# A change to a kernel

A Trainium2 kernel in Tile for eight cores. Each change is traced through the code before it is run; then its result is given, and at the end why.

## The inputs

From the reference program:

~~~python
kernel_name = 'mk_seq_postln_d1_jaxref_r8_812c93'
~~~

The reference program's inputs, by name, type and shape, before any split over the cores:

~~~text
L0_attn_hidden_states: bfloat16 [4, 256, 256]
L0_attn_W_in: bfloat16 [10304, 256]
L0_attn_conv_w: bfloat16 [6144, 4]
L0_attn_conv_b: bfloat16 [6144]
L0_attn_dt_bias: bfloat16 [64]
L0_attn_A_log: bfloat16 [64]
L0_attn_D: bfloat16 [64]
L0_attn_norm_weight: bfloat16 [4096]
L0_attn_W_out: bfloat16 [256, 4096]
L0_ffn_sim_matrix: bfloat16 [256, 32]
L0_ffn_gates: bfloat16 [32]
L0_ffn_w_q: bfloat16 [32, 64, 256]
L0_ffn_w_k: bfloat16 [32, 64, 256]
L0_ffn_w_v: bfloat16 [32, 64, 256]
L0_ffn_o_weights: bfloat16 [32, 64, 256]
~~~

## The kernel

This version passes the check below.

~~~python
import numpy as np
import ml_dtypes
import concourse.bass as bass
import concourse.tile as tile
from concourse import mybir
F32 = mybir.dt.float32
BF16 = mybir.dt.bfloat16
AF = mybir.ActivationFunctionType
OP = mybir.AluOpType
GROUPS = [list(range(8))]
def input_shard_spec():
    eight = ("core_a", "core_b", "hbm")
    return {
        "L0_attn_dt_bias": (eight,),
        "L0_attn_A_log": (eight,),
        "L0_attn_D": (eight,),
        "L0_attn_norm_weight": (eight,),
        "L0_attn_W_out": (None, eight),
    }
def _pack(c):
    off, cols, n = {}, [], 0
    for k, v in c.items():
        off[k] = (n, n + v.shape[1])
        n += v.shape[1]
        cols.append(v)
    return np.concatenate(cols, 1).astype(np.float32), off
def _constants():
    p = np.arange(128)
    side, part, head = (p // 32) % 2, (p // 8) % 4, p % 8
    c = {}
    c["m1"] = -(part >= 1).astype(np.float32)[:, None]
    c["m2"] = -(part == 2).astype(np.float32)[:, None]
    c["rs"] = (side == 0).astype(np.float32)[:, None]
    c["rb"] = -(side == 1).astype(np.float32)[:, None]
    c["s1"] = (side == 1).astype(np.float32)[:, None]
    lm = np.zeros((128, 8), np.float32)
    for h in range(8):
        lm[:, h] = (head == h) & (part < 3)
        if h >= 2:
            lm[:, h] -= (head == h - 2) & (part < 3)
    c["lmf"] = lm
    hl = np.zeros((128, 4), np.float32)
    hl[p, p % 4] = 1.0
    c["hl"] = hl
    j = np.arange(32)
    thr = np.zeros((128, 32), np.float32)
    thr[:32] = np.where(j[None, :] < j[:, None], -2.0e-38, 0.0)
    c["thr"] = thr
    c["id"] = np.eye(128, dtype=np.float32)
    cb = {}
    cb["id"] = np.eye(128, dtype=np.float32)
    m = np.where(p[None, :] < p[:, None], -3.0e38, 0.0).astype(np.float32)
    cb["lm"] = lm
    cb["rep8"] = (p[:, None] == np.arange(64)[None, :] % 8).astype(np.float32)
    cb["rep"] = (p[:, None] == p[None, :] // 4).astype(np.float32)
    cb["id64"] = (p[:, None] % 64 == np.arange(64)[None, :]).astype(np.float32)
    cb["id32"] = (p[:, None] % 32 == np.arange(32)[None, :]).astype(np.float32)
    cb["msk"] = m
    return _pack(c), _pack(cb)
def kernel(tc, ins, outs):
    nc = tc.nc
    x = ins["L0_attn_hidden_states"]
    w_in = ins["L0_attn_W_in"]
    out = outs[0]
    (ft, foff), (bt, boff) = _constants()
    fdram = nc.inline_tensor(ft, name="ftab")
    bdram = nc.inline_tensor(bt.astype(ml_dtypes.bfloat16), name="btab")
    from contextlib import ExitStack
    with ExitStack() as st:
        cp = st.enter_context(tc.tile_pool(name="cp", bufs=1))
        wk = st.enter_context(tc.tile_pool(name="wk", bufs=2))
        ps = st.enter_context(tc.tile_pool(name="ps", bufs=4, space=bass.MemoryType.PSUM))
        pd = st.enter_context(tc.tile_pool(name="pd", bufs=2, space=bass.MemoryType.PSUM))
        E = mybir.EngineType
        st.enter_context(tc.manual_schedule(engines={E.PE, E.Activation, E.DVE, E.Pool, E.SP}))
        def bank(dt=F32):
            return ps.tile([128, 512 if dt == F32 else 1024], dt, name="bank", tag="bank")
        wt = cp.tile([128, 2, 1280], BF16, name="wt")
        xt = cp.tile([128, 2, 1024], BF16, name="xt")
        wot = cp.tile([128, 4, 256], BF16, name="wot")
        fct = cp.tile([128, ft.shape[1]], F32, name="fct")
        bct = cp.tile([128, bt.shape[1]], BF16, name="bct")
        hv = cp.tile([128, 2], BF16, name="hv")
        convw = cp.tile([128, 6, 4], BF16, name="convw")
        rows = cp.tile([10, 128], BF16, name="rows")
        dv = cp.tile([128, 4], BF16, name="dv")
        wv = cp.tile([128, 16, 256], BF16, name="wv")
        wo = cp.tile([128, 16, 256], BF16, name="wo")
        xown = cp.tile([128, 256], BF16, name="xown")
        sim = cp.tile([128, 2, 32], BF16, name="sim")
        gts = cp.tile([32, 32], BF16, name="gts")
        cw = ins["L0_attn_conv_w"]
        cb = ins["L0_attn_conv_b"]
        xf = x[:, :, :].rearrange("b l d -> (b l) d")
        wdr = cp.tile([8, 256], BF16, name="wdr")
        nc.scalar.preload_act_table_set("natural_log_exp_and_others")
        nc.scalar.dma_start(out=bct[:], in_=bdram[:, :])
        nc.sync.dma_start_transpose(out=xt[:, :, 0:512], in_=xf[0:512, :])
        for j, k in enumerate(("L0_attn_dt_bias", "L0_attn_A_log")):
            nc.gpsimd.dma_start(out=hv[:, j:j + 1], in_=ins[k][:].unsqueeze(0).to_broadcast([16, 8]).unsqueeze(2))
        nc.gpsimd.dma_start(out=fct[:], in_=fdram[:, :])
        pid = nc.partition_id()
        nc.scalar.dma_start(out=wdr[:], in_=w_in[bass.ds(pid * 8 + 10240, 8), :])
        nc.sync.dma_start_transpose(out=wt[:, :, 0:512], in_=w_in[bass.ds(pid * 512 + 4096, 512), :])
        nc.sync.dma_start_transpose(out=xt[:, :, 512:1024], in_=xf[512:1024, :])
        nc.sync.dma_start_transpose(out=wt[:, :, 512:640], in_=w_in[bass.ds(pid * 128 + 8192, 128), :])
        nc.sync.dma_start_transpose(out=wt[:, :, 640:768], in_=w_in[bass.ds(pid * 128 + 9216, 128), :])
        nc.sync.dma_start_transpose(out=wt[:, :, 768:1280], in_=w_in[bass.ds(pid * 512, 512), :])
        nc.sync.dma_start_transpose(out=wot[:], in_=ins["L0_attn_W_out"][:, :])
        nc.gpsimd.dma_start(out=convw[:, 0:4, :], in_=cw[bass.ds(pid * 512, 512), :].rearrange("(i p) k -> p i k", p=128))
        nc.gpsimd.dma_start(out=convw[:, 4, :], in_=cw[bass.ds(pid * 128 + 4096, 128), :])
        for j in range(2):
            nc.gpsimd.dma_start(out=convw[64 * j:64 * j + 64, 5, :], in_=cw[bass.ds(pid * 128 + 5184 - 64 * j, 64), :])
        nc.sync.dma_start(out=rows[0:4, :], in_=cb[bass.ds(pid * 512, 512)].rearrange("(i p) -> i p", p=128))
        nc.sync.dma_start(out=rows[4:5, :], in_=cb[bass.ds(pid * 128 + 4096, 128)].unsqueeze(0))
        nc.sync.dma_start(out=rows[5:6, :], in_=cb[bass.ds(pid * 128 + 5120, 128)].unsqueeze(0))
        nc.sync.dma_start(out=rows[6:10, :], in_=ins["L0_attn_norm_weight"][:].rearrange("(i p) -> i p", p=128))
        for j in range(2):
            nc.sync.dma_start(out=dv[64 * j:64 * j + 64, :],
                              in_=ins["L0_attn_D"][:].rearrange("(i j) -> j i", j=2)[j:j + 1, :].to_broadcast([64, 4]))
        nc.sync.dma_start(out=xown[:], in_=xf[bass.ds(pid * 128, 128), :])
        nc.sync.dma_start(out=sim[:], in_=ins["L0_ffn_sim_matrix"][:, :].rearrange("(k c) e -> c k e", c=128))
        nc.sync.dma_start(out=gts[:], in_=ins["L0_ffn_gates"][:].unsqueeze(0).to_broadcast([32, 32]))
        nc.sync.dma_start(out=wv[:].rearrange("p a c -> p (a c)"), in_=ins["L0_ffn_w_v"][:, :, :].rearrange("e (l k) c -> (e l) (k c)", l=4))
        nc.sync.dma_start(out=wo[:].rearrange("p a c -> p (a c)"), in_=ins["L0_ffn_o_weights"][:, :, :].rearrange("e (l k) c -> (e l) (k c)", l=4))
        def F(k):
            a, b = foff[k]
            return fct[:, a:b]
        def B(k):
            a, b = boff[k]
            return bct[:, a:b]
        idb = B("id")
        warm = cp.tile([128, 512], BF16, name="warm")
        nc.vector.memset(warm[:], 0.0)
        def heat(n):
            pwm = bank()
            for _ in range(n):
                nc.tensor.matmul(pwm[:], lhsT=warm[:, 0:128], rhs=warm[:], start=True, stop=True, skip_group_check=True)
        heat(9)
        onesb = cp.tile([128, 128], BF16, name="onesb")
        nc.vector.memset(onesb[:], 1.0)
        onesf = cp.tile([128, 128], F32, name="onesf")
        nc.vector.memset(onesf[:], 1.0)
        keep = cp.tile([128, 2, 256], F32, name="keep")
        nc.vector.memset(keep[:], 1.0)
        nc.vector.memset(keep[:, 1, 0:1], 0.0)
        eps = cp.tile([128, 1], F32, name="eps")
        nc.vector.memset(eps[:], 1e-5)
        pads = cp.tile([128, 6, 4, 260], BF16, name="pads")
        nc.vector.memset(pads[:, :, :, 0:3], 0.0)
        zz = cp.tile([128, 60], BF16, name="zz")
        nc.vector.memset(zz[:], 0.0)
        wve = cp.tile([128, 8, 32], BF16, name="wve")
        nc.vector.memset(wve[:], 0.0)
        hcol = cp.tile([128, 2], F32, name="hcol")
        nc.vector.tensor_copy(hcol[:, 0:1], hv[:, 0:1])
        nega = cp.tile([128, 1], F32, name="nega")
        nc.scalar.activation(nega[:], hv[:, 1:2], AF.Exp)
        nc.vector.tensor_scalar(hcol[:, 1:2], nega[:], -1.0, None, OP.mult)
        wdt = cp.tile([128, 2, 8, 8], BF16, name="wdt")
        pwd = bank()
        for k in range(2):
            nc.tensor.matmul(pwd[:, 64 * k:64 * k + 64], lhsT=wdr[:, 128 * k:128 * k + 128], rhs=B("rep8")[0:8, :], start=True, stop=True)
        nc.vector.tensor_copy(wdt[:].rearrange("p k a h -> p (k a h)"), pwd[:, 0:128])
        dt = cp.tile([128, 2, 256], F32, name="dt")
        csr = cp.tile([128, 2, 256], BF16, name="csr")
        rr = cp.tile([128, 2, 256], BF16, name="rr")
        ls = cp.tile([128, 2, 256], BF16, name="ls")
        ll = cp.tile([128, 2, 8, 256], BF16, name="ll")
        dtf = dt[:].rearrange("p a l -> p (a l)")
        def dtz():
            zb = bank()
            for p in range(2):
                for k in range(2):
                    for b in range(2):
                        nc.tensor.matmul(zb[64 * b:64 * b + 64, 256 * p:256 * p + 256], lhsT=wdt[:, k].rearrange("p a h -> p (a h)"),
                                         rhs=xt[:, k, 256 * (2 * p + b):256 * (2 * p + b) + 256],
                                         start=(p == 0 and k == 0), stop=(k == 1),
                                         tile_position=(0, 64 * b), skip_group_check=True)
            za = cp.tile([128, 512], F32, name="za")
            nc.scalar.activation(za[:], zb[:], AF.Abs, bias=hcol[:, 0:1])
            nc.scalar.activation(za[:], za[:], AF.Exp, scale=-1.0)
            nc.scalar.activation(za[:], za[:], AF.Ln, bias=1.0)
            nc.vector.tensor_scalar(dtf, zb[:], hcol[:, 0:1], 0.0, OP.add, OP.max)
            return za
        def chain(za):
            nc.vector.tensor_tensor(dtf, dtf, za[:], OP.add)
            cs = cp.tile([128, 512], F32, name="cs")
            nc.vector.tensor_scalar(cs[:], dtf, hcol[:, 1:2], -100.0, OP.mult, OP.max)
            yield
            cc_ = cp.tile([128, 512], F32, name="cc")
            nc.vector.tensor_tensor_scan(cc_[:], keep[:].rearrange("p a l -> p (a l)"), cs[:], 0.0, OP.mult, OP.add)
            hi = cp.tile([128, 512], BF16, name="hi")
            nc.vector.tensor_copy(hi[:], cc_[:])
            yield
            r1 = cp.tile([128, 512], F32, name="r1")
            nc.vector.scalar_tensor_tensor(r1[:], hi[:], F("m1"), cc_[:], OP.mult, OP.add)
            md = cp.tile([128, 512], BF16, name="md")
            nc.vector.tensor_copy(md[:], r1[:])
            yield
            c2 = csr[:].rearrange("p a l -> p (a l)")
            nc.vector.scalar_tensor_tensor(c2, md[:], F("m2"), r1[:], OP.mult, OP.add)
            nc.vector.tensor_scalar(ls[:].rearrange("p a l -> p (a l)"), c2, F("s1"), F("rs"), OP.mult, OP.add)
            nc.vector.tensor_scalar(rr[:].rearrange("p a l -> p (a l)"), c2, F("rs"), F("rb"), OP.mult, OP.add)
            yield
        def lstack(eng, p, h0, h1):
            n = h1 - h0
            if eng is nc.vector:
                for h in range(h0, h1):
                    eng.tensor_scalar(ll[:, p, h, :], ls[:, p, :], F("lmf")[:, h:h + 1], None, OP.mult)
                return
            eng.tensor_tensor(ll[:, p, h0:h1, :], ls[:, p, :].unsqueeze(1).to_broadcast([128, n, 256]),
                              B("lm")[:, h0:h1].unsqueeze(2).to_broadcast([128, n, 256]), OP.mult)
        xbc = cp.tile([128, 6, 1024], BF16, name="xbc")
        gate = cp.tile([128, 4, 1024], BF16, name="gate")
        def evict_pad(pp, i, half, eng):
            o = pads[:, i, 2 * half:2 * half + 2, 3:259]
            s = pp[:].rearrange("p (b l) -> p b l", b=2)
            if eng == "act":
                nc.scalar.copy(o, s)
            else:
                nc.vector.tensor_copy(o, s)
        def proj_into(o, c0, half):
            for k in range(2):
                nc.tensor.matmul(o, lhsT=wt[:, k, c0:c0 + 128], rhs=xt[:, k, 512 * half:512 * half + 512],
                                 start=(k == 0), stop=(k == 1))
        def proj_bc(i, half, eng):
            pp = bank()
            for k in range(2):
                for r in range(2):
                    c0 = 128 * i + 64 * (r if i == 4 else 1 - r)
                    nc.tensor.matmul(pp[64 * r:64 * r + 64, :], lhsT=wt[:, k, c0:c0 + 64],
                                     rhs=xt[:, k, 512 * half:512 * half + 512], start=(k == 0), stop=(k == 1),
                                     tile_position=(0, 64 * r), skip_group_check=True)
            evict_pad(pp, i, half, eng)
        def proj_x(i, half, eng):
            pp = bank()
            for k in range(2):
                for r in range(4):
                    c0 = 128 * r + 32 * ((i + r) % 4)
                    nc.tensor.matmul(pp[32 * r:32 * r + 32, :], lhsT=wt[:, k, c0:c0 + 32],
                                     rhs=xt[:, k, 512 * half:512 * half + 512], start=(k == 0), stop=(k == 1),
                                     tile_position=(0, 32 * r), skip_group_check=True)
            evict_pad(pp, i, half, eng)
        def conv_bc(half, t):
            for k in range(4):
                for v in range(2):
                    for r in range(2):
                        c = (r + v) % 2
                        nc.tensor.matmul(t[r][64 * c:64 * c + 64, :].rearrange("p (b l) -> p b l", b=2),
                                         lhsT=dgb[64 * r:64 * r + 64, v, k, :],
                                         rhs=pads[64 * r:64 * r + 64, 4 + v, 2 * half:2 * half + 2, k:k + 256],
                                         start=(k == 0), stop=(k == 3), tile_position=(64 * r, 64 * c),
                                         skip_group_check=True)
        def silu_bc(half, t):
            for r in range(2):
                for v in range(2):
                    c = (r + v) % 2
                    q = slice(64 * c, 64 * c + 64)
                    nc.scalar.activation(xbc[q, 4 + v, 512 * half:512 * half + 512], t[r][q, :], AF.Silu, bias=cols[q, 4 + v:5 + v])
        def conv_x(half, t):
            for k in range(4):
                for i in range(4):
                    for r in range(4):
                        c = (i + r) % 4
                        nc.tensor.matmul(t[r][32 * c:32 * c + 32, :].rearrange("p (b l) -> p b l", b=2),
                                         lhsT=dg[32 * r:32 * r + 32, 4 * i + k, :],
                                         rhs=pads[32 * r:32 * r + 32, i, 2 * half:2 * half + 2, k:k + 256],
                                         start=(k == 0), stop=(k == 3), tile_position=(32 * r, 32 * c),
                                         skip_group_check=True)
        def silu(i, half, pc):
            nc.scalar.activation(xbc[:, i, 512 * half:512 * half + 512], pc, AF.Silu, bias=cols[:, i:i + 1])
        def gates(i):
            t = pd.tile([128, 2, 512], F32, name="gt", tag="d")
            for half in range(2):
                proj_into(t[:, half, :], 768 + 128 * i, half)
            nc.scalar.activation(gate[:, i, :].rearrange("p (a l) -> p a l", a=2), t[:], AF.Silu)
        ed = cp.tile([128, 2, 8, 2, 384], BF16, name="ed")
        dtiles = {}
        def decay(p, h):
            decay_mm(p, h)
            decay_exp(p, h)
        def decay2(p, h):
            for q in (h, h + 1):
                decay_mm(p, q)
            for q in (h, h + 1):
                decay_exp(p, q)
        def decay_mm(p, h):
            if h < 2:
                t = pd.tile([128, 2, 512], F32, name="dt2", tag="d")
                dtiles[p, h] = t
                for b in range(2):
                    nc.tensor.matmul(t[:, b].rearrange("p (j l) -> p j l", j=2)[:, :, 0:128], lhsT=idb,
                                     rhs=B("msk").unsqueeze(1).to_broadcast([128, 2, 128]),
                                     start=True, stop=False, skip_group_check=True)
            t = dtiles[p, h % 2]
            for s in range(2):
                for b in range(2):
                    r = slice(64 * b, 64 * b + 64)
                    o = t[:, b, 0:256] if s == 0 else t[:, b, 256:384]
                    nc.tensor.matmul(o, lhsT=ll[r, p, h, 128 * s:128 * s + 128], rhs=rr[r, p, 128 * s:256],
                                     start=False, stop=True, skip_group_check=True, tile_position=(64 * b, 0))
        def decay_exp(p, h):
            nc.scalar.activation(ed[:, p, h], dtiles[p, h % 2][:, :, 0:384], AF.Exp)
        sc = cp.tile([128, 4, 384], BF16, name="sc")
        def scores(b, eng):
            pscr = bank()
            t0 = 256 * b
            nc.tensor.matmul(pscr[:, 0:256], lhsT=xbc[:, 4, t0:t0 + 128], rhs=xbc[:, 5, t0:t0 + 256], start=True, stop=True)
            nc.tensor.matmul(pscr[:, 256:384], lhsT=xbc[:, 4, t0 + 128:t0 + 256], rhs=xbc[:, 5, t0 + 128:t0 + 256], start=True, stop=True)
            eng.tensor_copy(sc[:, b, :], pscr[:, 0:384])
        dtt = cp.tile([128, 8, 8], F32, name="dtt")
        def dt_t(p):
            pt = bank()
            for j in range(2):
                nc.tensor.transpose(pt[:, 128 * j:128 * j + 128], dt[:, p, 128 * j:128 * j + 128], F("id"))
            nc.vector.tensor_copy(dtt[:, 4 * p:4 * p + 4, :].rearrange("s (b j) h -> s j b h", b=2),
                                  pt[:, 0:256].rearrange("s (j b r) -> s j b r", j=2, b=2)[:, :, :, 0:8])
        xdt = cp.tile([128, 8, 512], BF16, name="xdt")
        def xtr(i, half):
            pt = bank(BF16)
            for t in range(4):
                tt = 4 * half + t
                nc.tensor.transpose(pt[:, 128 * t:128 * t + 128], xbc[:, i, 128 * tt:128 * tt + 128], idb)
            nc.vector.tensor_tensor(
                xdt[:, 4 * half:4 * half + 4, 128 * i:128 * i + 128].rearrange("p t (h q) -> p t h q", h=2),
                pt[:, 0:512].rearrange("p (t h q) -> p t h q", t=4, h=2),
                dtt[:, 4 * half:4 * half + 4, 2 * i:2 * i + 2].unsqueeze(3).to_broadcast([128, 4, 2, 64]), OP.mult)
        def mmul(p, h, eng=None):
            (eng or nc.vector).tensor_tensor(ed[:, p, h], ed[:, p, h], sc[:, 2 * p:2 * p + 2, :], OP.mult)
        g = cp.tile([128, 4, 1024], BF16, name="g")
        g2 = cp.tile([128, 4, 1024], BF16, name="g2")
        part = cp.tile([128, 8, 256], BF16, name="part")
        def ymm(*units):
            pys = [bank() for _ in units]
            for (i, half, eng), py in zip(units, pys):
                for j in range(2):
                    nc.tensor.matmul(py[64 * j:64 * j + 64, :], lhsT=diagD[:, i, 64 * j:64 * j + 64],
                                     rhs=xbc[:, i, 512 * half:512 * half + 512],
                                     start=True, stop=False, skip_group_check=True, tile_position=(0, 64 * j))
            for (i, half, eng), py in zip(units, pys):
                for bb in range(2):
                    for st_ in range(2):
                        for j in range(2):
                            h = 2 * i + j
                            rhs = ed[:, half, h, bb, 0:256] if st_ == 0 else ed[:, half, h, bb, 256:384]
                            c0 = 256 * bb + 128 * st_
                            nc.tensor.matmul(py[64 * j:64 * j + 64, c0:256 * bb + 256],
                                             lhsT=xdt[:, 2 * (2 * half + bb) + st_, 64 * h:64 * h + 64], rhs=rhs,
                                             start=False, stop=(bb == 1 and st_ == 1), skip_group_check=True,
                                             tile_position=(0, 64 * j))
            for (i, half, eng), py in zip(units, pys):
                n = 256 if eng == "split" else 512
                for c0 in range(0, 512, n):
                    sl = slice(512 * half + c0, 512 * half + c0 + n)
                    nc.vector.tensor_tensor(g[:, i, sl], py[:, c0:c0 + n], gate[:, i, sl], OP.mult)
                    if eng == "pool":
                        nc.gpsimd.tensor_tensor(g2[:, i, sl], g[:, i, sl], g[:, i, sl], OP.mult)
                    else:
                        nc.scalar.activation(g2[:, i, sl], g[:, i, sl], AF.Square)
        def rms_mm(pss, half, i0, i1):
            for t in range(4):
                for i in range(i0, i1):
                    q = 512 * half + 128 * t
                    nc.tensor.matmul(pss[:, t:t + 1], lhsT=g2[:, i, q:q + 128], rhs=onesb[:, 0:1], start=(t == 0 and i == 0),
                                     stop=(i == 3), skip_group_check=True)
        def rms_rs(pss):
            rs = wk.tile([128, 4], F32, name="rs")
            nc.scalar.activation(rs[:], pss[:, 0:4], AF.Ln, scale=1.0 / 512, bias=eps[:])
            nc.scalar.activation(rs[:], rs[:], AF.Exp, scale=-0.5)
            return rs
        def oproj(po, half, i):
            for t in range(4):
                q = 512 * half + 128 * t
                nc.tensor.matmul(po(t), lhsT=g[:, i, q:q + 128], rhs=wot[:, i, :],
                                 start=(i == 0 and t % 2 == 0), stop=(i == 3), skip_group_check=True)
        def evict_act(po, half, rs, ts):
            for t in ts:
                nc.scalar.activation(part[:, 4 * half + t, :], po(t), AF.Copy, scale=rs[:, t:t + 1])
        def evict_dve(po, half, rs, ts):
            for t in ts:
                nc.vector.tensor_scalar(part[:, 4 * half + t, :], po(t), rs[:, t:t + 1], None, OP.mult)
        cols = cp.tile([128, 10], F32, name="cols")
        dcol = cp.tile([128, 4], F32, name="dcol")
        cwp = cp.tile([128, 16], F32, name="cwp")
        dg = cp.tile([128, 16, 32], BF16, name="dg")
        dgb = cp.tile([128, 2, 4, 64], BF16, name="dgb")
        diagD = cp.tile([128, 4, 128], BF16, name="diagD")
        proj_x(0, 0, "act")
        proj_x(1, 0, "act")
        proj_x(2, 0, "act")
        za = dtz()
        proj_x(3, 0, "dve")
        pw_ = bank()
        for i in range(4):
            for r in range(4):
                b = (i + r) % 4
                nc.tensor.matmul(pw_[32 * r:32 * r + 32, 4 * i:4 * i + 4], lhsT=idb[:, 32 * b:32 * b + 32], rhs=convw[:, r, :],
                                 start=True, stop=True, tile_position=(0, 32 * r), skip_group_check=True)
        nc.vector.tensor_copy(cwp[:], pw_[:, 0:16])
        nc.gpsimd.tensor_tensor(dg[:], B("id32").unsqueeze(1).to_broadcast([128, 16, 32]),
                                cwp[:].unsqueeze(2).to_broadcast([128, 16, 32]), OP.mult)
        nc.gpsimd.tensor_tensor(dgb[:], B("id64").unsqueeze(1).unsqueeze(1).to_broadcast([128, 2, 4, 64]),
                                convw[:, 4:6, :].unsqueeze(3).to_broadcast([128, 2, 4, 64]), OP.mult)
        for i in range(4):
            proj_x(i, 1, "dve")
        d0 = [pd.tile([128, 2, 512], F32, name="cx", tag="d") for _ in range(2)]
        conv_x(0, [d0[r // 2][:, r % 2, :] for r in range(4)])
        prow = bank(BF16)
        nc.tensor.transpose(prow[:, 0:10], rows[:], idb[0:10, 0:10])
        nc.vector.tensor_copy(cols[:], prow[:, 0:10])
        nc.vector.tensor_copy(dcol[:], dv[:])
        for r in range(4):
            silu(r, 0, d0[r // 2][:, r % 2, :])
        steps = chain(za)
        for i, half in ((4, 0), (5, 0), (4, 1), (5, 1)):
            proj_bc(i, half, "dve")
            next(steps)
        for p in range(2):
            lstack(nc.gpsimd, p, 0, 8)
        recv = cp.tile([128, 8, 256], BF16, name="recv")
        with tc.collective(replica_groups=GROUPS, shared_outs=[recv[:]], sems=1) as cc:
            t1 = [bank() for _ in range(4)]
            conv_x(1, [t[:] for t in t1])
            for r in range(4):
                silu(r, 1, t1[r][:])
            tb = [pd.tile([128, 2, 512], F32, name="cb", tag="d") for _ in range(2)]
            for half in range(2):
                conv_bc(half, [tb[half][:, 0, :], tb[half][:, 1, :]])
                silu_bc(half, [tb[half][:, 0, :], tb[half][:, 1, :]])
            dt_t(0)
            dt_t(1)
            for i in range(4):
                xtr(i, 0)
            scores(0, nc.vector)
            scores(1, nc.vector)
            gates(0)
            xtr(0, 1)
            xtr(1, 1)
            gates(1)
            xtr(2, 1)
            xtr(3, 1)
            scores(2, nc.vector)
            scores(3, nc.vector)
            gates(2)
            gates(3)
            for i in range(4):
                nc.vector.tensor_scalar(diagD[:, i, :], idb, dcol[:, i:i + 1], None, OP.mult)
            for i in range(4):
                nc.vector.tensor_scalar(wot[:, i, :], wot[:, i, :], cols[:, 6 + i:7 + i], None, OP.mult)
            nc.scalar.preload_act_table_set("natural_log_exp_and_others")
            po, pss, rs = [None, None], [None, None], [None, None]
            def po_of(half):
                return lambda t: po[half][t // 2][:, 256 * (t % 2):256 * (t % 2) + 256]
            def start_oproj(half):
                po[half] = (bank(), bank())
            def finish(half):
                rs[half] = rms_rs(pss[half])
                evict_act(po_of(half), half, rs[half], (0, 1))
                evict_dve(po_of(half), half, rs[half], (2, 3))
            for j in range(8):
                half, i = j // 4, j % 4
                decay2(half, 2 * i)
                mmul(half, 2 * i)
                mmul(half, 2 * i + 1)
                if j >= 1:
                    h1, i1 = (j - 1) // 4, (j - 1) % 4
                    ymm((i1, h1, "act" if j == 7 else "pool"))
                if j >= 2:
                    h2, i2 = (j - 2) // 4, (j - 2) % 4
                    if i2 == 0:
                        start_oproj(h2)
                    oproj(po_of(h2), h2, i2)
                    if j == 5:
                        pss[0] = bank()
                        rms_mm(pss[0], 0, 0, 4)
                        finish(0)
            ymm((3, 1, "split"))
            oproj(po_of(1), 1, 2)
            pss[1] = bank()
            rms_mm(pss[1], 1, 0, 3)
            oproj(po_of(1), 1, 3)
            rms_mm(pss[1], 1, 3, 4)
            finish(1)
            inc = cc.remote_dma_broadcast_einops(recv[:], part[:], remote_sem=cc.sems[0], rearrange="R p S f -> S p R f")
            cc.wait_inc(cc.sems[0], inc, acquire=[recv[:]])
        simf = cp.tile([128, 2, 33], F32, name="simf")
        simsq = cp.tile([128, 2, 32], F32, name="simsq")
        nc.vector.tensor_tensor(simsq[:], sim[:], sim[:], OP.mult)
        psn = bank()
        for k in range(2):
            nc.tensor.matmul(psn[:, 0:32], lhsT=onesf[:], rhs=simsq[:, k, :], start=(k == 0), stop=(k == 1))
        invn = cp.tile([128, 32], F32, name="invn")
        nc.scalar.activation(invn[:], psn[:, 0:32], AF.Ln)
        nc.scalar.activation(invn[:], invn[:], AF.Exp, scale=-0.5)
        nc.vector.tensor_tensor(simf[:, :, 0:32], sim[:], invn[:].unsqueeze(1).to_broadcast([128, 2, 32]), OP.mult)
        sig = cp.tile([32, 32], F32, name="sig")
        nc.vector.tensor_scalar(sig[:], gts[:], -80.0, None, OP.max)
        nc.scalar.activation(sig[:], sig[:], AF.Exp, scale=-1.0)
        nc.vector.tensor_scalar(sig[:], sig[:], 1.0, None, OP.add)
        nc.vector.reciprocal(sig[:], sig[:])
        def rstd_of(src, between=None):
            stt = wk.tile([128, 6], F32, name="stt")
            nc.vector.bn_stats(stt[:], src)
            if between:
                between()
            mv = wk.tile([128, 2], F32, name="mv")
            nc.vector.bn_aggr(mv[:], stt[:])
            rstd = wk.tile([128, 1], F32, name="rstd")
            nc.scalar.activation(rstd[:], mv[:, 1:2], AF.Ln, bias=eps[:])
            nc.scalar.activation(rstd[:], rstd[:], AF.Exp, scale=-0.5)
            return mv, rstd
        pres = bank()
        nc.tensor.matmul(pres[:, 0:256], lhsT=idb, rhs=xown[:], start=True, stop=False)
        for r in range(8):
            nc.tensor.matmul(pres[:, 0:256], lhsT=idb, rhs=recv[:, r, :], start=False, stop=(r == 7))
        resh = cp.tile([128, 256], BF16, name="resh")
        resl = cp.tile([128, 256], BF16, name="resl")
        mv, rstd = rstd_of(pres[:, 0:256], lambda: nc.scalar.copy(resh[:], pres[:, 0:256]))
        nc.vector.tensor_tensor(resl[:], pres[:, 0:256], resh[:], OP.subtract)
        rsp = cp.tile([128, 2], BF16, name="rsp")
        nc.vector.tensor_copy(rsp[:, 0:1], rstd[:])
        nc.vector.tensor_tensor(rsp[:, 1:2], rstd[:], rsp[:, 0:1], OP.subtract)
        nmr = cp.tile([128, 1], F32, name="nmr")
        nc.vector.tensor_scalar(nmr[:], mv[:, 0:1], rstd[:], -1.0, OP.mult, OP.mult)
        pcol = bank()
        for k in range(2):
            for q, part_ in enumerate((resh, resl)):
                for u in range(2):
                    nc.tensor.matmul(pcol[:, k:k + 1], lhsT=part_[:, 128 * k:128 * k + 128], rhs=rsp[:, u:u + 1],
                                     start=(k == 0 and q == 0 and u == 0), stop=False, skip_group_check=True)
        nc.tensor.matmul(pcol[:, 0:2], lhsT=onesf[:], rhs=nmr[:].to_broadcast([128, 2]), start=False, stop=True, skip_group_check=True)
        scol = cp.tile([128, 2], F32, name="scol")
        nc.vector.tensor_copy(scol[:], pcol[:, 0:2])
        srec = cp.tile([128, 8, 2], F32, name="srec")
        with tc.collective(replica_groups=GROUPS, shared_outs=[srec[:]], sems=1) as cc:
            inc = cc.remote_dma_broadcast_einops(srec[:], scol[:], remote_sem=cc.sems[0], repeat="R p f -> S p R f")
            cc.wait_inc(cc.sems[0], inc, acquire=[srec[:]])
        x1 = cp.tile([128, 256], F32, name="x1")
        nc.vector.tensor_scalar(x1[:], pres[:, 0:256], mv[:, 0:1], rstd[:], OP.subtract, OP.mult)
        x1h = cp.tile([128, 256], BF16, name="x1h")
        nc.scalar.copy(x1h[:], x1[:])
        x1l = cp.tile([128, 256], BF16, name="x1l")
        nc.gpsimd.tensor_tensor(x1l[:], x1[:], x1h[:], OP.subtract)
        pair = (pid // 2) * 2
        nc.vector.tensor_tensor(simf[:, :, 32], srec[:, bass.ds(pair, 1), :].rearrange("p a f -> p (a f)"),
                                srec[:, bass.ds(pair + 1, 1), :].rearrange("p a f -> p (a f)"), OP.add)
        paff = bank()
        for k in range(2):
            nc.tensor.matmul(paff[0:32, 0:33], lhsT=simf[:, k, 32:33].to_broadcast([128, 32]), rhs=simf[:, k, :],
                             start=(k == 0), stop=(k == 1))
        px = bank(BF16)
        for k in range(2):
            nc.tensor.transpose(px[:, 128 * k:128 * k + 128], x1h[:, 128 * k:128 * k + 128], idb)
        x1t = cp.tile([128, 2, 128], BF16, name="x1t")
        pf = bank()
        nc.tensor.matmul(pf[:, 0:256], lhsT=idb, rhs=x1h[:], start=True, stop=False)
        nc.tensor.matmul(pf[:, 0:256], lhsT=idb, rhs=x1l[:], start=False, stop=False)
        rn = cp.tile([32, 1], F32, name="rn")
        nc.scalar.activation(rn[:], paff[0:32, 32:33], AF.Ln)
        nc.scalar.activation(rn[:], rn[:], AF.Exp, scale=-0.5)
        lg = cp.tile([32, 32], F32, name="lg")
        nc.vector.scalar_tensor_tensor(lg[:], paff[0:32, 0:32], rn[:], sig[:], OP.mult, OP.subtract)
        lt = cp.tile([32, 32], F32, name="lt")
        nc.vector.transpose(lt[:], lg[:])
        lc = lt[:, 0:1]
        mx = cp.tile([32, 4], F32, name="mx")
        nc.vector.tensor_reduce(mx[:, 0:1], lg[:], mybir.AxisListType.X, OP.max)
        nc.vector.tensor_scalar(mx[:, 1:2], mx[:, 0:1], 0.0, -1.0, OP.max, OP.mult)
        gm = cp.tile([32, 1], F32, name="gm")
        nc.vector.tensor_scalar(gm[:], lc, 0.0, None, OP.max)
        ex = cp.tile([32, 1], F32, name="ex")
        nc.scalar.activation(ex[:], gm[:], AF.Exp, bias=mx[:, 1:2])
        nc.scalar.copy(x1t[:].rearrange("p k t -> p (k t)"), px[:, 0:256])
        cnt = cp.tile([32, 1], F32, name="cnt")
        junk = cp.tile([32, 32], F32, name="junk")
        nc.vector.scalar_tensor_tensor(junk[:], lg[:], lc, F("thr")[0:32, :], OP.subtract, OP.is_gt, accum_out=cnt[:])
        nc.vector.tensor_scalar(mx[:, 2:3], mx[:, 0:1], 0.0, 16.0, OP.is_le, OP.mult)
        act = cp.tile([32, 1], F32, name="act")
        nc.vector.tensor_scalar(act[:], lc, 0.0, None, OP.is_gt)
        nc.vector.scalar_tensor_tensor(mx[:, 3:4], cnt[:], mx[:, 2:3], act[:], OP.is_lt, OP.max)
        rt = cp.tile([32, 1], BF16, name="rt")
        nc.vector.tensor_tensor(rt[:], ex[:], mx[:, 3:4], OP.mult)
        prt = bank()
        nc.tensor.matmul(prt[:, 0:1], lhsT=B("rep")[0:32, :], rhs=rt[:], start=True, stop=True)
        nc.tensor.matmul(prt[:, 1:2], lhsT=onesb[0:32, :], rhs=rt[:], start=True, stop=True)
        zs = zz[:, 28:32]
        nc.vector.tensor_scalar(zs, F("hl"), prt[:, 0:1], None, OP.mult)
        rin = cp.tile([128, 1], F32, name="rin")
        nc.vector.reciprocal(rin[:], prt[:, 1:2])
        pv = bank()
        for c in range(2):
            for k in range(16):
                o = 128 * c + 32 * (k // 4) + 4 * (k % 4)
                nc.tensor.matmul(pv[:, o:o + 4], lhsT=wv[:, k, 128 * c:128 * c + 128], rhs=zs, start=True, stop=True,
                                 skip_group_check=True)
        nc.vector.tensor_scalar(wve[:, :, 0:16], pv[:, 0:256].rearrange("p (a q) -> p a q", q=32)[:, :, 0:16], rin[:], None, OP.mult)
        pw = bank()
        for k in range(4):
            for q in range(4):
                nc.tensor.matmul(pw[32 * q:32 * q + 32, 0:256], lhsT=zz[:, 28 - 4 * k:60 - 4 * k], rhs=wo[:, 4 * q + k, :],
                                 start=(k == 0), stop=(k == 3), tile_position=(0, 32 * q), skip_group_check=True)
        woe = cp.tile([128, 256], BF16, name="woe")
        nc.scalar.activation(woe[:], pw[:, 0:256], AF.Copy, scale=rin[:])
        pcb = bank()
        for k in range(2):
            nc.tensor.matmul(pcb[:, 0:128], lhsT=wve[:, 4 * k:4 * k + 4, :].rearrange("p a q -> p (a q)"),
                             rhs=x1t[:, k, :], start=(k == 0), stop=(k == 1))
        cmb = cp.tile([128, 128], BF16, name="cmb")
        nc.vector.tensor_copy(cmb[:], pcb[:, 0:128])
        nc.tensor.matmul(pf[:, 0:256], lhsT=cmb[:], rhs=woe[:], start=False, stop=True)
        fin = cp.tile([128, 256], BF16, name="fin")
        mv2, rstd2 = rstd_of(pf[:, 0:256])
        nc.vector.tensor_scalar(fin[:], pf[:, 0:256], mv2[:, 0:1], rstd2[:], OP.subtract, OP.mult)
        allf = cp.tile([128, 8, 256], BF16, name="allf")
        with tc.collective(replica_groups=GROUPS, shared_outs=[allf[:]], sems=1) as cc:
            inc = cc.remote_dma_broadcast_einops(allf[:], fin[:], remote_sem=cc.sems[0], repeat="R p f -> S p R f")
            cc.wait_inc(cc.sems[0], inc, acquire=[allf[:]])
        nc.sync.dma_start(out=out[:, :, :].rearrange("b (r p) d -> p (b r) d", p=128), in_=allf[:])
~~~

## The check

Each version is built for the chip and then run in the instruction-level simulator with its race detector on. The run must end, and the outputs must be finite and agree with the reference within bounds. A version can fail by a data race, a semaphore race, a deadlock, NaN or inf, wrong values, a read of memory that it has not written, or a refusal by the build. The simulator fills memory that was never written with NaN and refuses most reads of bytes that still belong to an earlier tile. Tile gives a tile its slot at its first write; tiles of one tag take their slots in the order in which the code first writes them, while other ready work may be reordered; a deadlock over slots is found when the kernel is built. The race detector takes semaphore waits and drains, with what follows from them, as order. Queue order serves between TensorE's matmuls and transposes, except in the row-tile case below; on another engine it does not order a compute instruction's write after an earlier compute instruction's read, whatever the distance. It also counts as data races, when nothing orders them, two engines on one PSUM bank and 32-partition quadrant, reads included; two matmuls from different row tiles of one tiling mode into one bank and quadrant; and two Pool instructions in which different Q7 cores both read or both write the same 16 partitions, the cores being counted from each operand's start partition. A wait on an engine's compute instruction covers its earlier compute instructions. Most reads of SBUF or PSUM bytes last written under another tensor's name are refused, padding included.

## Change 1, to the kernel above

~~~diff
--- before.py
+++ after.py
@@ -101,6 +101,11 @@
         nc.gpsimd.dma_start(out=fct[:], in_=fdram[:, :])
         pid = nc.partition_id()
         nc.scalar.dma_start(out=wdr[:], in_=w_in[bass.ds(pid * 8 + 10240, 8), :])
+        nc.scalar.dma_start(out=rows[0:4, :], in_=cb[bass.ds(pid * 512, 512)].rearrange("(i p) -> i p", p=128))
+        nc.scalar.dma_start(out=rows[4:6, 0:64], in_=cb[4096:6144].rearrange("(a n) -> a n", a=2)[:, bass.ds(pid * 128, 64)])
+        nc.scalar.dma_start(out=rows[4:5, 64:128], in_=cb[bass.ds(pid * 128 + 5184, 64)].unsqueeze(0))
+        nc.scalar.dma_start(out=rows[5:6, 64:128], in_=cb[bass.ds(pid * 128 + 4160, 64)].unsqueeze(0))
+        nc.scalar.dma_start(out=rows[6:10, :], in_=ins["L0_attn_norm_weight"][:].rearrange("(i p) -> i p", p=128))
         nc.sync.dma_start_transpose(out=wt[:, :, 0:512], in_=w_in[bass.ds(pid * 512 + 4096, 512), :])
         nc.sync.dma_start_transpose(out=xt[:, :, 512:1024], in_=xf[512:1024, :])
         nc.sync.dma_start_transpose(out=wt[:, :, 512:640], in_=w_in[bass.ds(pid * 128 + 8192, 128), :])
@@ -111,10 +116,6 @@
         nc.gpsimd.dma_start(out=convw[:, 4, :], in_=cw[bass.ds(pid * 128 + 4096, 128), :])
         for j in range(2):
             nc.gpsimd.dma_start(out=convw[64 * j:64 * j + 64, 5, :], in_=cw[bass.ds(pid * 128 + 5184 - 64 * j, 64), :])
-        nc.sync.dma_start(out=rows[0:4, :], in_=cb[bass.ds(pid * 512, 512)].rearrange("(i p) -> i p", p=128))
-        nc.sync.dma_start(out=rows[4:5, :], in_=cb[bass.ds(pid * 128 + 4096, 128)].unsqueeze(0))
-        nc.sync.dma_start(out=rows[5:6, :], in_=cb[bass.ds(pid * 128 + 5120, 128)].unsqueeze(0))
-        nc.sync.dma_start(out=rows[6:10, :], in_=ins["L0_attn_norm_weight"][:].rearrange("(i p) -> i p", p=128))
         for j in range(2):
             nc.sync.dma_start(out=dv[64 * j:64 * j + 64, :],
                               in_=ins["L0_attn_D"][:].rearrange("(i j) -> j i", j=2)[j:j + 1, :].to_broadcast([64, 4]))
@@ -136,7 +137,7 @@
             pwm = bank()
             for _ in range(n):
                 nc.tensor.matmul(pwm[:], lhsT=warm[:, 0:128], rhs=warm[:], start=True, stop=True, skip_group_check=True)
-        heat(9)
+        heat(6)
         onesb = cp.tile([128, 128], BF16, name="onesb")
         nc.vector.memset(onesb[:], 1.0)
         onesf = cp.tile([128, 128], F32, name="onesf")
@@ -211,7 +212,8 @@
                 return
             eng.tensor_tensor(ll[:, p, h0:h1, :], ls[:, p, :].unsqueeze(1).to_broadcast([128, n, 256]),
                               B("lm")[:, h0:h1].unsqueeze(2).to_broadcast([128, n, 256]), OP.mult)
-        xbc = cp.tile([128, 6, 1024], BF16, name="xbc")
+        xbc = cp.tile([128, 4, 1024], BF16, name="xbc")
+        mix = cp.tile([128, 2, 1024], BF16, name="mix")
         gate = cp.tile([128, 4, 1024], BF16, name="gate")
         def evict_pad(pp, i, half, eng):
             o = pads[:, i, 2 * half:2 * half + 2, 3:259]
@@ -254,10 +256,7 @@
                                          skip_group_check=True)
         def silu_bc(half, t):
             for r in range(2):
-                for v in range(2):
-                    c = (r + v) % 2
-                    q = slice(64 * c, 64 * c + 64)
-                    nc.scalar.activation(xbc[q, 4 + v, 512 * half:512 * half + 512], t[r][q, :], AF.Silu, bias=cols[q, 4 + v:5 + v])
+                nc.scalar.activation(mix[:, r, 512 * half:512 * half + 512], t[r], AF.Silu, bias=cols[:, 4 + r:5 + r])
         def conv_x(half, t):
             for k in range(4):
                 for i in range(4):
@@ -303,12 +302,12 @@
         def decay_exp(p, h):
             nc.scalar.activation(ed[:, p, h], dtiles[p, h % 2][:, :, 0:384], AF.Exp)
         sc = cp.tile([128, 4, 384], BF16, name="sc")
-        def scores(b, eng):
-            pscr = bank()
-            t0 = 256 * b
-            nc.tensor.matmul(pscr[:, 0:256], lhsT=xbc[:, 4, t0:t0 + 128], rhs=xbc[:, 5, t0:t0 + 256], start=True, stop=True)
-            nc.tensor.matmul(pscr[:, 256:384], lhsT=xbc[:, 4, t0 + 128:t0 + 256], rhs=xbc[:, 5, t0 + 128:t0 + 256], start=True, stop=True)
-            eng.tensor_copy(sc[:, b, :], pscr[:, 0:384])
+        def scores_mm(b, r, pscr):
+            q = slice(64 * r, 64 * r + 64)
+            for s0, n, o in ((0, 256, 0), (128, 128, 256)):
+                t0 = 256 * b + s0
+                nc.tensor.matmul(pscr[:, o:o + n], lhsT=mix[q, r, t0:t0 + 128], rhs=mix[q, 1 - r, t0:t0 + n],
+                                 start=False, stop=True, tile_position=(64 * r, 0), skip_group_check=True)
         dtt = cp.tile([128, 8, 8], F32, name="dtt")
         def dt_t(p):
             pt = bank()
@@ -316,6 +315,18 @@
                 nc.tensor.transpose(pt[:, 128 * j:128 * j + 128], dt[:, p, 128 * j:128 * j + 128], F("id"))
             nc.vector.tensor_copy(dtt[:, 4 * p:4 * p + 4, :].rearrange("s (b j) h -> s j b h", b=2),
                                   pt[:, 0:256].rearrange("s (j b r) -> s j b r", j=2, b=2)[:, :, :, 0:8])
+        def scores_pair(b, between):
+            pp = (bank(), bank())
+            for p in pp:
+                nc.tensor.matmul(p[:, 0:384], lhsT=warm[:, 0:128], rhs=warm[:, 0:384], start=True, stop=False, skip_group_check=True)
+            scores_mm(b, 0, pp[0])
+            scores_mm(b + 1, 1, pp[1])
+            between()
+            scores_mm(b + 1, 0, pp[1])
+            scores_mm(b, 1, pp[0])
+            return pp
+        def evict_scores(b, p):
+            nc.vector.tensor_copy(sc[:, b, :], p[:, 0:384])
         xdt = cp.tile([128, 8, 512], BF16, name="xdt")
         def xtr(i, half):
             pt = bank(BF16)
@@ -388,9 +399,8 @@
         diagD = cp.tile([128, 4, 128], BF16, name="diagD")
         proj_x(0, 0, "act")
         proj_x(1, 0, "act")
+        za = dtz()
         proj_x(2, 0, "act")
-        za = dtz()
-        proj_x(3, 0, "dve")
         pw_ = bank()
         for i in range(4):
             for r in range(4):
@@ -402,86 +412,105 @@
                                 cwp[:].unsqueeze(2).to_broadcast([128, 16, 32]), OP.mult)
         nc.gpsimd.tensor_tensor(dgb[:], B("id64").unsqueeze(1).unsqueeze(1).to_broadcast([128, 2, 4, 64]),
                                 convw[:, 4:6, :].unsqueeze(3).to_broadcast([128, 2, 4, 64]), OP.mult)
-        for i in range(4):
-            proj_x(i, 1, "dve")
-        d0 = [pd.tile([128, 2, 512], F32, name="cx", tag="d") for _ in range(2)]
-        conv_x(0, [d0[r // 2][:, r % 2, :] for r in range(4)])
+        proj_x(3, 0, "dve")
         prow = bank(BF16)
         nc.tensor.transpose(prow[:, 0:10], rows[:], idb[0:10, 0:10])
         nc.vector.tensor_copy(cols[:], prow[:, 0:10])
-        nc.vector.tensor_copy(dcol[:], dv[:])
+        proj_x(0, 1, "dve")
+        proj_x(1, 1, "dve")
+        d0 = [pd.tile([128, 2, 512], F32, name="cx", tag="d") for _ in range(2)]
+        conv_x(0, [d0[r // 2][:, r % 2, :] for r in range(4)])
+        proj_x(2, 1, "dve")
+        proj_x(3, 1, "dve")
         for r in range(4):
             silu(r, 0, d0[r // 2][:, r % 2, :])
         steps = chain(za)
-        for i, half in ((4, 0), (5, 0), (4, 1), (5, 1)):
-            proj_bc(i, half, "dve")
-            next(steps)
-        for p in range(2):
-            lstack(nc.gpsimd, p, 0, 8)
+        next(steps)
+        proj_bc(4, 0, "dve")
+        proj_bc(5, 0, "dve")
+        next(steps)
+        dt_t(0)
+        dt_t(1)
+        proj_bc(4, 1, "dve")
+        proj_bc(5, 1, "dve")
         recv = cp.tile([128, 8, 256], BF16, name="recv")
         with tc.collective(replica_groups=GROUPS, shared_outs=[recv[:]], sems=1) as cc:
-            t1 = [bank() for _ in range(4)]
-            conv_x(1, [t[:] for t in t1])
+            tb0 = [bank() for _ in range(2)]
+            conv_bc(0, tb0)
+            silu_bc(0, tb0)
+            d1 = [pd.tile([128, 2, 512], F32, name="cx", tag="d") for _ in range(2)]
+            conv_x(1, [d1[r // 2][:, r % 2, :] for r in range(4)])
             for r in range(4):
-                silu(r, 1, t1[r][:])
-            tb = [pd.tile([128, 2, 512], F32, name="cb", tag="d") for _ in range(2)]
-            for half in range(2):
-                conv_bc(half, [tb[half][:, 0, :], tb[half][:, 1, :]])
-                silu_bc(half, [tb[half][:, 0, :], tb[half][:, 1, :]])
-            dt_t(0)
-            dt_t(1)
+                silu(r, 1, d1[r // 2][:, r % 2, :])
+            for _ in steps:
+                pass
+            for p in range(2):
+                lstack(nc.gpsimd, p, 0, 8)
+            xtr(0, 0)
+            xtr(1, 0)
+            tb1 = [bank() for _ in range(2)]
+            conv_bc(1, tb1)
+            silu_bc(1, tb1)
+            xtr(2, 0)
+            ps0, ps1 = scores_pair(0, lambda: xtr(3, 0))
+            gates(0)
+            evict_scores(0, ps0)
+            evict_scores(1, ps1)
+            gates(1)
+            nc.vector.tensor_copy(dcol[:], dv[:])
             for i in range(4):
-                xtr(i, 0)
-            scores(0, nc.vector)
-            scores(1, nc.vector)
-            gates(0)
+                nc.vector.tensor_scalar(diagD[:, i, :], idb, dcol[:, i:i + 1], None, OP.mult)
             xtr(0, 1)
             xtr(1, 1)
-            gates(1)
-            xtr(2, 1)
-            xtr(3, 1)
-            scores(2, nc.vector)
-            scores(3, nc.vector)
             gates(2)
             gates(3)
-            for i in range(4):
-                nc.vector.tensor_scalar(diagD[:, i, :], idb, dcol[:, i:i + 1], None, OP.mult)
-            for i in range(4):
-                nc.vector.tensor_scalar(wot[:, i, :], wot[:, i, :], cols[:, 6 + i:7 + i], None, OP.mult)
             nc.scalar.preload_act_table_set("natural_log_exp_and_others")
-            po, pss, rs = [None, None], [None, None], [None, None]
+            po, pss = [None, None], [None, None]
             def po_of(half):
-                return lambda t: po[half][t // 2][:, 256 * (t % 2):256 * (t % 2) + 256]
-            def start_oproj(half):
-                po[half] = (bank(), bank())
-            def finish(half):
-                rs[half] = rms_rs(pss[half])
-                evict_act(po_of(half), half, rs[half], (0, 1))
-                evict_dve(po_of(half), half, rs[half], (2, 3))
+                if half == 1:
+                    return lambda t: po[1][:, t // 2, 256 * (t % 2):256 * (t % 2) + 256]
+                return lambda t: po[0][t // 2][:, 256 * (t % 2):256 * (t % 2) + 256]
             for j in range(8):
                 half, i = j // 4, j % 4
-                decay2(half, 2 * i)
+                h2, i2 = (j - 2) // 4, (j - 2) % 4
+                decay(half, 2 * i)
                 mmul(half, 2 * i)
+                if j == 2:
+                    po[0] = (bank(), bank())
+                if 2 <= j < 6:
+                    oproj(po_of(0), 0, i2)
+                elif j == 6:
+                    pss[0] = bank()
+                    rms_mm(pss[0], 0, 0, 4)
+                decay(half, 2 * i + 1)
                 mmul(half, 2 * i + 1)
                 if j >= 1:
-                    h1, i1 = (j - 1) // 4, (j - 1) % 4
-                    ymm((i1, h1, "act" if j == 7 else "pool"))
-                if j >= 2:
-                    h2, i2 = (j - 2) // 4, (j - 2) % 4
-                    if i2 == 0:
-                        start_oproj(h2)
-                    oproj(po_of(h2), h2, i2)
-                    if j == 5:
-                        pss[0] = bank()
-                        rms_mm(pss[0], 0, 0, 4)
-                        finish(0)
+                    ymm(((j - 1) % 4, (j - 1) // 4, "pool"))
+                if j == 0:
+                    xtr(2, 1)
+                    xtr(3, 1)
+                    pa, pb = scores_pair(2, lambda: None)
+                    evict_scores(2, pa)
+                    evict_scores(3, pb)
+                if j == 1:
+                    for i in range(4):
+                        nc.vector.tensor_scalar(wot[:, i, :], wot[:, i, :], cols[:, 6 + i:7 + i], None, OP.mult)
+                if j == 6:
+                    rs0 = rms_rs(pss[0])
+                    evict_dve(po_of(0), 0, rs0, (0, 1))
+            evict_act(po_of(0), 0, rs0, (2, 3))
+            po[1] = pd.tile([128, 2, 512], F32, name="po", tag="d")
+            oproj(po_of(1), 1, 0)
+            oproj(po_of(1), 1, 1)
             ymm((3, 1, "split"))
             oproj(po_of(1), 1, 2)
             pss[1] = bank()
             rms_mm(pss[1], 1, 0, 3)
             oproj(po_of(1), 1, 3)
             rms_mm(pss[1], 1, 3, 4)
-            finish(1)
+            rs1 = rms_rs(pss[1])
+            evict_act(po_of(1), 1, rs1, (0, 1))
+            evict_dve(po_of(1), 1, rs1, (2, 3))
             inc = cc.remote_dma_broadcast_einops(recv[:], part[:], remote_sem=cc.sems[0], rearrange="R p S f -> S p R f")
             cc.wait_inc(cc.sems[0], inc, acquire=[recv[:]])
         simf = cp.tile([128, 2, 33], F32, name="simf")
~~~

### Trace

1. The hunks in order.
 - The `rows` loads move from SP to the Activation queue, with rows 4 and 5 filled in 64-column halves.
 - `heat(9)` becomes `heat(6)`.
 - `xbc` shrinks to four slabs, and a new `mix` [128, 2, 1024] holds B and C.
 - `silu_bc` makes one 128-partition activation per `r`.
 - `scores` becomes `scores_mm` (K=64, `tile_position=(64 * r, 0)`), `scores_pair` (two `bank` tiles) and `evict_scores`.
 - `dtz`, `proj_x`, `prow`, `conv_x`, `chain` and `dt_t` are reordered.
 - Inside the collective, `conv_bc` moves to `bank` tiles, `conv_x(1)` to tag `d`, and `po[1]` to tag `d`.
 - The j loop splits `decay2` and delays the half-0 finish.

2. Are the bias rows right?
 - `cb[4096:6144]` split by `a=2` gives B at 4096 and C at 5120. Row 4 columns 0:64 are therefore B0, and row 5 columns 0:64 are C0.
 - Row 4 columns 64:128 come from 5184, which is C1. Row 5 columns 64:128 come from 4160, which is B1.
 - All ten rows and all 128 columns are written before `nc.tensor.transpose(prow[:, 0:10], rows[:], ...)`.

3. Does `mix` match those biases?
 - `proj_bc(4)` puts B block r on rows 64r. `proj_bc(5)` puts C block 1-r there.
 - `conv_bc` writes `t[r]` at `c = (r + v) % 2`. So t[0] holds B0 low and C1 high, and t[1] holds C0 low and B1 high.
 - Columns 4 and 5 of `cols` read B0|C1 and C0|B1. The biases agree.
 - `silu_bc` receives bare tiles from `tb0`, where an AP was passed before. Whether the builder takes a tile without `[:]` is not printed, so nothing rests on it.

4. Are the `scores_mm` operands paired properly?
 - For r=0, `mix[0:64, 0]` is B0 and `mix[0:64, 1]` is C0. For r=1, `mix[64:128, 1]` is B1 and `mix[64:128, 0]` is C1.
 - Both operands start at partition 64r, matching the row tile, and M is 128.
 - For block b the outputs are columns 0:256 (rhs of 256) and 256:384 (rhs of 128 from t0+128). These are the old shapes.

5. Does accumulation with `start=False` hold? The line `matmul(p[:, 0:384], lhsT=warm[:, 0:128], rhs=warm[:, 0:384], start=True, stop=False` clears the bank's bits, then writes zeros and sets the bits of 0:384 in all four quadrants. `warm` was memset to 0. Both row halves then add onto zero, so the arithmetic sum is B0·C0 + B1·C1.

6. Which row tiles write which bank in `scores_pair`? The second call is `scores_pair(2, lambda: None)`, made at j=0. Its PE order is:
 - zeroing pp[0], then zeroing pp[1];
 - `scores_mm(2, 0, pp[0])`: two matmuls, rows 0-63;
 - `scores_mm(3, 1, pp[1])`: two matmuls, rows 64-127;
 - `between()`, which issues nothing;
 - `scores_mm(3, 0, pp[1])`: two matmuls, rows 0-63;
 - `scores_mm(2, 1, pp[0])`: two matmuls, rows 64-127.
 
 The last row-64 matmul into pp[1] is followed directly by a row-0 matmul into pp[1]. Both are 64-row, 128-column tiles. Both write all four quadrants, and the first of the row-0 pair covers columns 0:256 that the other tile also adds into.

7. Does anything order those two? Both are PE instructions.
 - The row-0 matmul reads `mix` slabs whose ACT writes were already needed by the row-64 one.
 - Its bank is already held since the zeroing, so no slot wait falls between them. The DVE reader `evict_scores` comes only afterwards.
 - The Trainium skill's PSUM page states that different row tiles may not access one PSUM bank at the same time, that software must synchronise them, and that two such writes into one bank and quadrant raise the collision. Its TensorE page describes row tiles running concurrently, starting about 4 ns apart.
 - Tile gives two TensorE instructions queue order only, and that does not suffice across row tiles. The access is unordered.

8. What of pp[0] in that pair, and of the first pair? In pp[0], row tile 0 and then row tile 64 write with only the four pp[1] matmuls between, and no PE wait on PE's own completion. In the first pair, `xtr(3, 0)` puts four full-array transposes between. Any wait they carry is on other engines' work, not on the just-issued matmuls. Whether a change of tiling mode separates them is not needed, because the second pair has no such separator.

9. Was the pattern present before?
 - Old `scores` used K=128 without row tiles.
 - `conv_bc` and `conv_x` send row tile r only to `t[r]`, one bank each.
 - `decay_mm` sends row 64b only to `t[:, b]`, one bank each. Its mask matmul is full-array, another mode.
 
 The change is the first place where two row tiles of one mode share a bank.

10. Do the slots of tag `bank` (4) deadlock?
 - Around the first pair, first writes run xtr, xtr, tb1, tb1, xtr(2,0), ps0, ps1, xtr(3,0). When xtr(3,0) writes, ps0 and ps1 hold two slots; the others free through ACT's `silu_bc(1, tb1)` and the DVE multiply of xtr(2,0), both earlier in their queues.
 - In the loop, `po[0]` holds two slots from j=2, leaving two for `ymm` and, at j=6, `pss[0]`. The `ymm` bank frees on its DVE multiply, and `rms_rs` frees `pss[0]`. No cycle appears.

11. Tag `d` (2 slots): d0 frees by `silu(r, 0, ...)` before d1. d1 frees before `gates`. Decay tiles for p=1 start at j=4, after p=0's last exp at j=3. `po[1]` follows j=7, where ACT's exps on h=6 and h=7 are already issued. Its eight oproj regions use two banks, with `start` on even t clearing each bank once.

12. Is `dt_t` moved too early? `dt_t(0)` comes after the first `next(steps)`, which has issued `tensor_tensor(dtf, dtf, za[:], OP.add)`, the last write of `dt`. `for _ in steps` finishes `ls` and `rr` before `lstack`. `wot` is scaled at j=1, ahead of `oproj` at j=2. `dcol` is copied before `diagD`.

13. Weighing: values, bias layout, slots and moved reads close on the printed lines. The certain fault is in `scores_pair`: row tiles 64 and 0 accumulate into one bank and all its quadrants back to back, with no wait, most plainly in the pair started with `lambda: None`. The bare tile given to `activation` is a lesser, undecided risk. The forecast is a data race report on PSUM.

Verdict before the run: it fails with a data race (chance of passing: 15 in 100).

### Result

The version failed with a data race.

~~~text
concourse.bass_interp.WorkerRaceCondition: Worker process crashed during simulation: 1 (exit code 1), 2 (exit code 1), 3 (exit code 1), 4 (exit code 1), 5 (exit code 1), 6 (exit code 1), 7 (exit code 1), 8 (exit code 1)
Worker 1 raised bass_rust.PsumBankConflict: PSUM bank conflict (core 0): PE WRITE(bank_582) and the earlier PE WRITE(bank_582) both use PSUM bank 3, partitions 0-31, and nothing orders them: the earlier instruction is PE instruction #586 and engine PE is only synchronized with PE instructions through #566. PSUM collision: two Tensor Engine matmuls from different row tiles (stationary operands at SBUF partitions 64 and 0, tiling mode 64x128) write the same PSUM bank quadrant (partitions 0-127 and 0-127) without ordering. The PE array runs different row tiles of one tiling mode concurrently; on  [cut]
Prior Instruction I-588 :  PE Matmult out=[dt.float32@bank_582_set+256:[[512, 128], [1, 128]]] in=[dt.bfloat16@mix_199_set+131456:[[2048, 64], [1, 128]], dt.bfloat16@mix_199_set+132480:[[2048, 64], [1, 128]]] start_tensor_calc=False stop_tensor_calc=True tile_size=(64, 128) tile_position=(64, 0) ldweights=False  layer=timed_kernel
Current Instruction I-595 :  PE Matmult out=[dt.float32@bank_582_set:[[512, 128], [1, 256]]] in=[dt.bfloat16@mix_199_set+1280:[[2048, 64], [1, 256]], dt.bfloat16@mix_199_set+256:[[2048, 64], [1, 128]]] start_tensor_calc=False stop_tensor_calc=True tile_size=(64, 128) tile_position=(0, 0) ldweights=False  layer=timed_kernel
Prior Instruction Traceback:
File "kernel.py", line 455, in kernel
ps0, ps1 = scores_pair(0, lambda: xtr(3, 0))
File "kernel.py", line 323, in scores_pair
scores_mm(b + 1, 1, pp[1])
File "kernel.py", line 309, in scores_mm
nc.tensor.matmul(pscr[:, o:o + n], lhsT=mix[q, r, t0:t0 + 128], rhs=mix[q, 1 - r, 
~~~

## Trying a fix

Steps 6 to 8 found this fault. I-588 is the last matmul of `scores_mm(b + 1, 1, pp[1])` in the first pair; I-595 opens `scores_mm(b + 1, 0, pp[1])`. Both write bank 3 in mode 64x128, after synchronization through #566 only. Every bank of both pairs needs a wait or an explicit drain between its two row tiles.

~~~diff
--- before.py
+++ after.py
@@ -316,4 +316,5 @@
             nc.vector.tensor_copy(dtt[:, 4 * p:4 * p + 4, :].rearrange("s (b j) h -> s j b h", b=2),
                                   pt[:, 0:256].rearrange("s (j b r) -> s j b r", j=2, b=2)[:, :, :, 0:8])
+        seen = cp.tile([128, 4, 2], F32, name="seen")
         def scores_pair(b, between):
             pp = (bank(), bank())
@@ -322,4 +323,6 @@
             scores_mm(b, 0, pp[0])
             scores_mm(b + 1, 1, pp[1])
+            for q in range(2):
+                nc.vector.tensor_copy(seen[:, b + q, :], pp[q][:, 255:257])
             between()
             scores_mm(b + 1, 0, pp[1])
~~~

Each small copy waits for the first row tile's matmuls, reading a column of both outputs, and the other row tile's matmul must wait for that read. Both banks of both pairs are covered. Accumulation stays in PSUM, no bank slot is added, and `seen` takes 32 bytes per partition. The probes precede `xtr(3, 0)` on DVE and need only matmuls already issued, so no cycle arises. The remaining risk is a later fault hidden by this one. Chance of passing: 80 in 100.

The patched version passed the check.

The run confirms that a copy out of each bank between its two row tiles supplies the missing order, in both pairs; the patched version was not run on a chip. The patch cures the fault: a PE to DVE to PE round trip is a real wait. It gives up the direct run from one row tile to the next and adds two small DVE reads per pair. Which copy is needed was not tested alone.

## Why change 1 failed

The rule is in the message and on the Trainium skill's PSUM page: different row tiles of one tiling mode must not write one PSUM bank and quadrant unordered. Before the change `scores` contracted all 128 rows in one tile, so queue order served.

A run on a chip would be harmed too. The PSUM page records error 1004 for such writes at 4 or more fp32 columns. Whether the transposes would separate the first pair in silicon is not settled.

The trace in hindsight. Steps 6 to 8 decided it, with the true cause.

Step 11 is false at "Its eight oproj regions use two banks": `for t in range(4)` gives four regions of 256 columns, two per bank, each written four times over i.

The result settles step 8's open question for the checker: full-array transposes between the tiles give no order. It settles step 3's doubt too, since the bare `t[r]` got through the build and stays in the patched version.

To carry over. When different row tiles of one tiling mode write one PSUM bank and quadrant, as when one contraction is split over them, look for a wait between the tiles. Neither queue order, disjoint columns nor full-array transposes between them counted as order here.
